# A change to a kernel

A Trainium2 kernel in raw Bass. Each change is traced through the code before it is run; then its result is given, and at the end why.

## The inputs

The reference program's inputs, by name, type and shape:

~~~text
L0_attn_x: float32 [8, 1024, 256]
L0_attn_A: float32 [256, 16, 16]
L0_attn_Bm: float32 [256, 16]
L0_attn_Cm: float32 [256, 16]
L0_attn_Dm: float32 [256]
L0_attn_ln_w: float32 [256]
L0_attn_ln_b: float32 [256]
L0_attn_W_out: float32 [256, 256]
L0_attn_b_out: float32 [256]
L0_ffn_router_weight: float32 [8, 256]
L0_ffn_correction_bias: float32 [8]
L0_ffn_w_gate: float32 [8, 256, 128]
L0_ffn_w_up: float32 [8, 256, 128]
L0_ffn_w_down: float32 [8, 128, 256]
L0_ffn_sw_gate: float32 [256, 128]
L0_ffn_sw_up: float32 [256, 128]
L0_ffn_sw_down: float32 [128, 256]
L1_attn_w_qkv: float32 [768, 256]
L1_attn_w_o: float32 [256, 256]
L1_ffn_wg: float32 [256, 8]
L1_ffn_w1: float32 [8, 256, 1024]
L1_ffn_b1: float32 [8, 1024]
L1_ffn_w2: float32 [8, 1024, 256]
L1_ffn_b2: float32 [8, 256]
~~~

## The kernel

This version passes the check below. Parts that the changes do not touch are left out, as marked.

~~~python
import concourse.bass as bass
from concourse import mybir
from contextlib import ExitStack
class Steps:
    def __init__(self, eng, sem):
        self.eng, self.sem, self.n, self.trip, self.per, self.base, self.first = eng, sem, 0, None, 0, 0, 0
    def mark(self, ins):
        ins.then_inc(self.sem, 1)
        self.n += 1
    def value(self):
        return self.n if self.trip is None else self.trip * self.per + (self.n - self.first * self.per)
    def settle(self):
        self.eng.wait_ge(self.sem, self.value())
    def run(self, ins):
        self.mark(ins)
        self.settle()
    def enter(self, trip, per, first=0):
        self.trip, self.per, self.base, self.first = trip, per, self.n, first
    def leave(self, trips):
        assert self.n == self.base + self.per, (self.n, self.base, self.per)
        self.n, self.trip = self.base + self.per * trips, None
# ... lines 22 to 24 left out
):
    f32, f32r, bf16 = mybir.dt.float32, mybir.dt.float32r, mybir.dt.bfloat16
    u32, i32 = mybir.dt.uint32, mybir.dt.int32
    ALU, ACT, AX = mybir.AluOpType, mybir.ActivationFunctionType, mybir.AxisListType
    ds = bass.ds
    P = 128
    NB, S, D = x_in.shape
    TB = S // P
    NT = NB * TB
    N = NB * S
# ... lines 35 to 37 left out
    DK = D // P
    E, _, I = wg_in.shape
# ... lines 40 to 42 left out
    ROW = D + 2
    Q0 = 2 * NT + E
    CAP = 2 * N // E
    CT = CAP // P
    TRASH = Q0 * P
# ... lines 48 to 55 left out
    disp = nc.dram_tensor("dispatched", [TRASH + 2 * N, ROW], f32).ap()
    yexp = nc.dram_tensor("expert_rows", [2 * N + Q0 * P, D], f32).ap()
    y_h = yexp[0:2 * N, :].rearrange("(h t p k) d -> h p t k d", p=P, t=4, k=2)
    disp1 = disp[0:E * CAP, :].rearrange("(n t p) c -> n p t c", p=P, t=4)
    NBLK = E * CT // 4
    ctx = ExitStack()
    with ctx:
        def sb(name, shape, dt=f32, c=ctx):
            return c.enter_context(nc.sbuf_tensor(name, shape, dt))
# ... lines 65 to 67 left out
        def sem(name):
            if name not in sems:
                sems[name] = ctx.enter_context(nc.semaphore(name))
            return sems[name]
# ... lines 72 to 85 left out
        gates = sb("gates", [P, NT, 2])
        slot_u = sb("slot_u", [P, NT, 2], u32)
# ... lines 88 to 100 left out
        gt = ub[:, :, 0:NT]
        gm = ub[:, :, NT:2 * NT].rearrange("p (r c) t -> p r t c", c=CG)
        kev = vb[0:CG, :, 0:P]
        cB.close()
        yb = sb("yb", [P, NT, D])
        rdiff = sb("rdiff", [P, NT])
        valid1 = sb("valid1", [P, NT, 2])
        gates1 = sb("gates1", [P, NT, 2])
        vq1 = sb("vq1", [P, E * CT])
        tq1 = sb("tq1", [P, E * CT])
# ... lines 111 to 115 left out
        xn = sb("xn", [P, NT, ROW], f32, cX)
# ... lines 117 to 142 left out
        rt = [sb(f"rt{i}", [P, NT, E], f32, cQ) for i in range(7)]
        mb = sb("mb", [P, NT, E], bf16, cQ)
        r1 = [sb(f"r1_{i}", [P, NT, 2], f32, cQ) for i in range(6)]
        iq = sb("iq", [P, Q0], f32, cQ)
        iq128 = sb("iq128", [P, Q0], f32, cQ)
        trq = sb("trq", [P, Q0], f32, cQ)
        nvq = sb("nvq", [P, Q0], f32, cQ)
        i64 = sb("i64", [P, NT], f32, cQ)
        se = [sb(f"se{i}", [P, E], f32, cQ) for i in range(6)]
        cQ.close()
        th = sb("th", [P, TR, CG, P], f32, cS)
        vst = sb("vst", [P, 2, P], f32, cS)
        hb = sb("hb", [P, 2, CG, NT], f32, cS)
        cS.close()
        woT = sb("woT", [P, DK, D], f32, cE1)
        wvT = sb("wvT", [P, DK, D], f32, cE1)
        waT = sb("waT", [P, DK, D], f32, cE1)
        cM = ExitStack()
        wdn = sb("wdn", [P, E, D], f32, cM)
        er = sb("er", [P, 2, 4, ROW], f32, cM)
        eT = sb("eT", [P, 2, DK, P], f32, cM)
        esg = sb("esg", [P, 2, I], f32, cM)
        eh = sb("eh", [P, 2, I], f32, cM)
        ehT = sb("ehT", [P, 2, P], f32, cM)
        ey = sb("ey", [P, 2, 4, D], f32, cM)
        wraw = sb("wraw", [P, 3, DK, D], f32, cM)
        cM.close()
        cE = ExitStack()
        xg = sb("xg", [P, 4, D], f32, cE)
        xs4 = sb("xs4", [P, 4, D], f32, cE)
        z4 = sb("z4", [P, 4, D], f32, cE)
        n4 = sb("n4", [P, 4, D], f32, cE)
        pair = sb("pair", [P, 2, DK, 4 * P], f32, cE)
        xT4, gT4 = pair[:, 0, :, :], pair[:, 1, :, :]
        vrep = pair[:, :, :, :].rearrange("p a k c -> p (a k c)").rearrange("p (k b m) -> p k b m", k=DK, b=NB)
        sl4 = sb("sl4", [P, 4 * P], f32, cE)
        hT4 = sb("hT4", [P, 4 * P], f32, cE)
        nT = sb("nT", [P, 2, DK, 2 * P], f32, cE)
        wg1 = sb("wg1", [P, DK, E], f32, cE)
        bo_r = sb("bo_r", [33, D], f32r, cE)
        bo_h = sb("bo_h", [33, D], f32r, cE)
        one_r = sb("one_r", [33, P], f32r, cE)
        xsum = sb("xsum", [P, DK, NB, TB // 2], f32, cE)
        xtot = sb("xtot", [P, DK, NB], f32, cE)
        val = sb("val", [P, DK, NB], f32, cE)
        est = sb("est", [P, 4, 6], f32, cE)
        emv = sb("emv", [P, 4, 2], f32, cE)
        evar = sb("evar", [P, 2, 4], f32, cE)
# ... lines 191 to 197 stand in the diff
        pos1s = sb("pos1s", [P, NT], f32, cE)
        carry = sb("carry", [P, 2, E], f32, cE)
        one64 = sb("one64", [P, E * TB], f32, cE)
        slot1 = sb("slot1", [P, NT, 2], u32, cE)
        f64 = [sb(f"f64_{i}", [P, NT], f32, cE) for i in range(3)]
        g64 = z4[:, :, :].rearrange("p a d -> p (a d)")[:, 0:NT * E].rearrange("p (t e) -> p t e", e=E)
        t128 = sb("t128", [P, E, CT], f32, cE)
        c8 = sb("c8", [P, E], f32, cE)
        cE.close()
        cE1.close()
        cX.close()
        cF = ExitStack()
        hTh = sb("hTh", [P, HK, 4 * P], f32r, cF)
        hTl = sb("hTl", [P, HK, 4 * P], f32r, cF)
        hf = sb("hf", [P, 2, 4 * P], f32, cF)
        w1h = sb("w1h", [P, 2, DK, H], f32r, cF)
        w1l = sb("w1l", [P, 2, DK, H], f32r, cF)
        w2h = sb("w2h", [P, 2, HK, D], f32r, cF)
        w2l = sb("w2l", [P, 2, HK, D], f32r, cF)
        wr = sb("wr", [P, HK * D], f32, cF)
        fr = sb("fr", [P, 2, 4, ROW], f32, cF)
        fTh = sb("fTh", [P, DK, 4 * P], f32r, cF)
        fTl = sb("fTl", [P, DK, 4 * P], f32r, cF)
        fy = sb("fy", [P, 4, D], f32, cF)
        b1c = sb("b1c", [P, E, HK], f32, cF)
        b2r = sb("b2r", [P, 2, D], f32, cF)
        cF.close()
        cO = ExitStack()
        ol = sb("ol", [P, 2, 4, 2, D], f32, cO)
        oo = sb("oo", [P, 2, 4, D], f32, cO)
        cO.close()
        bank = [pb(f"bank{i}", [P, 512]) for i in range(8)]
        def view(i, pat, **k):
            return bank[i][:, :].rearrange(pat, **k)
        LV = 7
        chunks = []
        for lv in range(LV):
            gr = 512 // ((1 << lv) + P)
            chunks += [(lv, g, min(gr, NG - g)) for g in range(0, NG, gr)]
        def level(lv):
            return [(n, g, gr) for n, (l, g, gr) in enumerate(chunks) if l == lv]
        def before(n):
            lv, g, gr = chunks[n]
# ... lines 241 to 252 left out
        disp_fill = disp[0:TRASH, :].rearrange("(a p) c -> p a c", p=P)
        @block.sync
        def _(sp):
# ... lines 256 to 258 left out
            with nc.allow_non_contiguous_dma(reason="small"):
# ... lines 260 to 283 left out
                toep = bass.AP(kpad.tensor, 0, [[CG * 2 * P, NG], [1, P], [2 * P, CG], [1, P]])
# ... lines 285 to 295 left out
                disp0 = disp[0:TRASH, :].rearrange("(u a p) c -> u p a c", p=P, a=4)
# ... lines 297 to 316 left out
                sp.wait_ge(sem("att_add"), NB)
# ... lines 318 to 338 left out
        def _(pool):
# ... lines 340 to 346 left out
            nc.gpsimd.affine_select(out=ident[:, :], in_=ident[:, :], compare_op=ALU.not_equal, fill=1.0, base=0,
                                    pattern=[[-1, P]], channel_multiplier=1).then_inc(sem("consts"), 1)
            nc.gpsimd.affine_select(out=flip[:, :], in_=flip[:, :], compare_op=ALU.not_equal, fill=1.0, base=1 - P,
                                    pattern=[[1, P]], channel_multiplier=1).then_inc(sem("consts"), 1)
            nc.gpsimd.affine_select(out=tri[:, :], in_=tri[:, :], compare_op=ALU.is_gt, fill=0.0, base=0,
                                    pattern=[[1, P]], channel_multiplier=-1).then_inc(sem("consts"), 1)
            nc.gpsimd.affine_select(out=mask8[:, :], in_=mask8[:, :], compare_op=ALU.is_ge, fill=0.0, base=0,
                                    pattern=[[-ST, CG]], channel_multiplier=1).then_inc(sem("consts"), 1)
            pool.wait_ge(sem("consts"), 4)
            nc.gpsimd.affine_select(out=mask8[:, :], in_=mask8[:, :], compare_op=ALU.is_gt, fill=0.0, base=ST,
                                    pattern=[[ST, CG]], channel_multiplier=-1).then_inc(sem("consts"), 1)
            io = dict(allow_small_or_imprecise_dtypes=True)
            nc.gpsimd.iota(part[:, :], [[0, 1]], base=0, channel_multiplier=1, **io).then_inc(sem("consts"), 1)
            nc.gpsimd.iota(iota8[:, :], [[1, E]], base=0, channel_multiplier=0, **io).then_inc(sem("consts"), 1)
            nc.gpsimd.iota(w8[:, :], [[-1, E]], base=E, channel_multiplier=0, **io).then_inc(sem("consts"), 1)
            nc.gpsimd.iota(xn[:, :, D:D + 1], [[2 * P, NT], [0, 1]], base=0, channel_multiplier=2, **io).then_inc(sem("consts"), 1)
            for b in range(NB):
                pool.wait_ge(sem("ln0_var"), b + 1)
                nc.gpsimd.tensor_tensor(rstd[:, b % 2, :], vare[:, b % 2, :], half_neg[:, :], ALU.pow).then_inc(sem("ln0_rstd"), 1)
            pool.wait_ge(sem("logits0"), 1)
            pool.wait_ge(sem("xn_done"), NB)
            nc.gpsimd.iota(iq[:, :], [[1, Q0]], base=0, channel_multiplier=0, **io).then_inc(sem("iotas"), 1)
            nc.gpsimd.iota(iq128[:, :], [[P, Q0]], base=0, channel_multiplier=0, **io).then_inc(sem("iotas"), 1)
            nc.gpsimd.iota(trq[:, :], [[P, Q0]], base=2 * N, channel_multiplier=1, **io).then_inc(sem("iotas"), 1)
            nc.gpsimd.iota(i64[:, :], [[P, NT]], base=0, channel_multiplier=0, **io).then_inc(sem("iotas"), 1)
            nc.gpsimd.memset(hs[:, :, :, 0], 0.0).then_inc(sem("states"), 1)
            pool.wait_ge(sem("routed0"), 1)
            pool.wait_ge(sem("xn_done"), NB)
            pool.wait_ge(sem("filled0"), 16 * (Q0 // 2))
            for i in range(NT):
                for k in range(2):
                    nc.gpsimd.indirect_dma_start(disp, bass.IndirectOffsetOnAxis(ap=slot_u[:, i, k:k + 1], axis=0),
                                                 xn[:, i, :], None).then_inc(sem("dispatched0"), 16)
            pool.wait_ge(sem("dispatched0"), 16 * 2 * NT)
            pool.sem_inc(sem("scattered0"), 1)
            with pool.Fori(0, Q0 // 8) as t:
                for r in range(2):
                    pool.wait_ge(sem("e_idxu"), t * 2 + (r + 1))
                    for a in range(4):
                        pool.wait_ge(sem("ey"), t * 8 + (4 * r + a + 1))
                        pool.sem_inc(sem("pool_passed"), 1)
                        nc.gpsimd.indirect_dma_start(yexp, bass.IndirectOffsetOnAxis(ap=eidx[:, r, a, :], axis=0), ey[:, r, a, :], None).then_inc(sem(f"e_out{r}"), 16)
            for r in range(2):
                pool.wait_ge(sem(f"e_out{r}"), 64 * (Q0 // 8))
            pool.sem_inc(sem("e_stored"), 1)
# ... lines 392 to 397 stand in the diff
            def pows(k, n):
                pool.wait_ge(sem(("z_var", "x1_var")[k]), n + 1)
# ... lines 400 to 408 stand in the diff
                nc.gpsimd.tensor_tensor(xg[:, :, :], xg[:, :, :], xn[:, 4 * n:4 * n + 4, 0:D], ALU.add).then_inc(sem("xg_sum"), 1)
                if n >= 5:
                    put1((n - 5) // 2, (n - 5) % 2)
                if n + 1 < 2 * NB:
                    pows(0, n + 1)
# ... lines 414 to 423 stand in the diff
                src = (w1_v, w2_v)[k][ds(e, 1)].rearrange("o p k h -> p (o k) h")
                pool.dma_start(wr[:, :].rearrange("p (k h) -> p k h", k=(DK, HK)[k]), src).then_inc(sem("wr_in"), 16)
            def split(k, e, r):
                hi, lo = ((w1h, w1l), (w2h, w2l))[k]
                pool.wait_ge(sem("wr_in"), e * 32 + 16 * (k + 1))
                pool.sem_inc(sem("pool_passed"), 1)
                fl = "p a b -> p (a b)"
                nc.gpsimd.tensor_copy(hi[:, r, :, :].rearrange(fl), wr[:, :]).then_inc(sem("w_split"), 1)
                pool.wait_ge(sem("w_split"), e * 4 + 2 * k + 1)
                nc.gpsimd.tensor_tensor(lo[:, r, :, :].rearrange(fl), wr[:, :], hi[:, r, :, :].rearrange(fl), ALU.subtract).then_inc(sem("w_split"), 1)
                pool.wait_ge(sem("w_split"), e * 4 + 2 * k + 2)
                pool.sem_inc(sem("pool_passed"), 1)
            def load_b(e, r):
                pool.dma_start(b2r[:, r, :], b2_in[ds(e, 1), :].rearrange("o d -> (o d)").partition_broadcast(P)).then_inc(sem("b2_in"), 16)
            def put2(n):
                pool.wait_ge(sem("fy"), n + 1)
                pool.sem_inc(sem("pool_passed"), 1)
                for j in range(4):
                    nc.gpsimd.indirect_dma_start(yexp, bass.IndirectOffsetOnAxis(ap=idxu[:, j, :], axis=0), fy[:, j, :], None).then_inc(sem("f_out"), 16)
            pool.wait_ge(sem("att_add"), NB)
            load_w(0, 0, 0)
            split(0, 0, 0)
            load_w(1, 0, 0)
            load_b(0, 0)
            split(1, 0, 0)
            def expert(e, r, last=False):
                put2(e * 4)
                if not last:
                    load_w(0, e + 1, 1 - r)
                    load_b(e + 1, 1 - r)
                put2(e * 4 + 1)
                if not last:
                    split(0, e + 1, 1 - r)
                    load_w(1, e + 1, 1 - r)
                put2(e * 4 + 2)
                if not last:
                    split(1, e + 1, 1 - r)
                put2(e * 4 + 3)
            with pool.Fori(0, E // 2 - 1) as t:
                for r in range(2):
                    expert(t * 2 + r, r)
            expert(E - 2, 0)
            expert(E - 1, 1, True)
# ... lines 467 to 469 left out
        def _(act):
# ... lines 471 to 476 left out
            act.wait_ge(sem("v0"), 1)
            nc.scalar.activation(vb[:, :, P - 1:P], bank[7][:, 2 * NG:3 * NG].unsqueeze(2), ACT.Copy).then_inc(sem("v_first"), 1)
            def ln_part(b, h):
                if h == TB // 2:
                    act.wait_ge(sem("ln0_rows"), b + 1)
                    nc.scalar.activation(xn[:, b * TB:(b + 1) * TB, 0:D], nst[:, b % 2, :, :], ACT.Copy).then_inc(sem("xn_done"), 1)
# ... lines 483 to 488 left out
            def store_chunk(n):
                lv, g, gr = chunks[n]
                m = 1 << lv
                if n == level(LV - 1)[0][0]:
                    act.wait_ge(sem("v_done"), n)
                    nc.scalar.activation(vv[:, :, m:P], vb[:, :, m:P], ACT.Copy).then_inc(sem("v_half"), 1)
                    nc.scalar.activation(vv[:, :, P:P + 1], bc[:, NG:2 * NG].unsqueeze(2), ACT.Copy).then_inc(sem("v_half"), 1)
# ... lines 496 to 560 left out
            def end_copy(n):
# ... lines 562 to 565 left out
                nc.scalar.activation(xs4[:, :, :], xn[:, ds(n * 4, 4), 0:D], ACT.Copy).then_inc(sem("xs4"), 1)
# ... lines 567 to 584 left out
            def end_rows(n):
                act.wait_ge(sem("n4"), n + 1)
                act.sem_inc(sem("act_passed"), 1)
                nc.scalar.activation(xn[:, ds(n * 4, 4), 0:D], n4[:, :, :], ACT.Copy).then_inc(sem("xn1"), 1)
            def end_nT(n, b, r):
                for j in range(2):
                    act.wait_ge(sem("nT_ps"), n * 2 + (j + 1))
                    if not isinstance(n, int) or n >= 1:
                        act.wait_ge(sem("lg_ps"), n * 2 + (j - 1))
                        act.wait_ge(sem("nT"), n * 4)
                    act.sem_inc(sem("act_passed"), 1)
                    for k in range(DK):
                        nc.scalar.activation(nT[:, j, k, :], bank[6][:, k * 2 * P:(k + 1) * 2 * P], ACT.Copy,
                                             accum_out=xsum[:, k, ds(b, 1), 2 * r + j]).then_inc(sem("nT"), 1)
# ... lines 599 to 664 left out
        def _(pe):
# ... lines 666 to 720 left out
            last.then_inc(sem("v0"), 1)
# ... lines 722 to 751 left out
            for g in range(NG):
                if g >= 4:
                    pe.wait_ge(sem("g_used"), g - 3)
                nc.tensor.matmul(bank[3 + g % 4][:, :].rearrange("p (t c) -> p t c", c=CG), pt[:, g, :], xn[:, :, g * CG:(g + 1) * CG],
# ... lines 756 to 766 left out
            def out_pair(u, h2):
                t = u * 2 + h2
                for r in range(2):
# ... lines 770 to 776 left out
                    for l in range(CG):
                        last = nc.tensor.matmul(bank[6 + r][:, l * NT:(l + 1) * NT], th[:, 2 * h2 + r, l, :],
                                                xn[:, :, ds(t * 2 * CG + (r * CG + l), 1)].rearrange("p i o -> p (i o)"),
# ... lines 780 to 797 left out
            def expert_registers(name):
# ... lines 799 to 801 left out
                def value(a):
                    return bass.RuntimeValue.of_register_unchecked(regs[a + 3], min_val=0, max_val=E - 1)
# ... lines 804 to 897 left out
            def end_router(n, b, r):
                for j in range(2):
                    pe.wait_ge(sem("n4"), n + 1)
                    if not isinstance(n, int) or n or j:
                        pe.wait_ge(sem("nT"), n * 4 + 2 * j)
# ... lines 903 to 906 left out
                    pe.wait_ge(sem("nT"), n * 4 + (2 * j + 2))
                    if j == 0 and not (isinstance(b, int) and b == 0):
                        pe.wait_ge(sem("slot1" if r else "lg1"), b)
                    for a in range(2):
                        o = (4 * r + 2 * j + a) * E
                        for k in range(DK):
                            last = nc.tensor.matmul(bank[7][:, o:o + E], nT[:, j, k, a * P:(a + 1) * P], wg1[:, k, :], start=(k == 0), stop=(k == DK - 1))
# ... lines 914 to 948 left out
            pe.wait_ge(sem("xtot"), 1)
            for m in range(DK):
                for k in range(DK):
                    last = nc.tensor.matmul(bank[4][:, m * NB:(m + 1) * NB], wvT[:, k, m * P:(m + 1) * P], xtot[:, k, :],
# ... lines 953 to 957 left out
                    pe.wait_ge(sem("att_add"), b - 1)
# ... lines 959 to 998 left out
            pe.wait_ge(sem("att_add"), NB)
# ... lines 1000 to 1008 left out
        def _(dve):
# ... lines 1010 to 1012 left out
            st = Steps(dve, sem("dve_steps"))
# ... lines 1014 to 1017 left out
            w.run(v.tensor_tensor(ub[:, :, P:].rearrange("p g (l m) -> p g l m", l=CG), a_in.unsqueeze(2).broadcast_to(full),
                                  mask8[:, :].unsqueeze(1).unsqueeze(3).broadcast_to(full), ALU.mult))
# ... lines 1020 to 1022 left out
            w.mark(v.tensor_copy(ub[:, :, P - 1], bc[:, 0:NG]))
            fb = [P, NG, CG]
            w.run(v.tensor_tensor(bbd[:, :, :], bc[:, 0:NG].unsqueeze(2).broadcast_to(fb), mask8[:, :].unsqueeze(1).broadcast_to(fb), ALU.mult))
            dve.sem_inc(sem("bc"), 1)
            def ln_stats(b):
                r = b % 2
                dve.wait_ge(sem(f"x_in{r}"), b // 2 * 16 + 16)
                for j in range(TB):
                    st.mark(v.bn_stats(bst[:, r, j, :], xl[:, r, j, :]))
                st.settle()
                for j in range(TB):
                    st.mark(v.bn_aggr(mv[:, r, j, :], bst[:, r, j, :]))
# ... lines 1035 to 1037 left out
            def ln_rows(b):
# ... lines 1039 to 1043 left out
                for j in range(TB):
                    st.mark(v.tensor_scalar(nst[:, r, j, :], xl[:, r, j, :], mv[:, r, j, 0:1], rstd[:, r, j:j + 1],
                                            ALU.subtract, ALU.mult))
# ... lines 1047 to 1063 left out
            def bce(ap):
                return ap.unsqueeze(1).broadcast_to([P, NT, E])
            def bct(ap):
                return ap.unsqueeze(2).broadcast_to([P, NT, E])
            def first_max(m, oh, tmp, val, key):
                c.run(v.reduce_max(val, m, AX.X))
# ... lines 1070 to 1072 left out
                c.run(v.tensor_tensor(tmp, tmp, bce(w8[:, :]), ALU.mult))
                yield
                c.run(v.reduce_max(key, tmp, AX.X))
# ... lines 1076 to 1079 left out
            def routing():
# ... lines 1081 to 1087 left out
                c.mark(v.tensor_tensor(hi[:, :, :, 0], pair[:, :, :, 0], pair[:, :, :, 1], ALU.max))
# ... lines 1089 to 1092 left out
                c.mark(v.tensor_tensor(a[:, :, :].rearrange(fl), hi[:, :, 0, 0], hi[:, :, 1, 0], ALU.max))
                c.mark(v.tensor_tensor(b[:, :, :].rearrange(fl), hi[:, :, 0, 0], hi[:, :, 1, 0], ALU.min))
# ... lines 1095 to 1100 left out
                c.run(v.tensor_tensor(e_[:, :, 0], a[:, :, 0], a[:, :, 1], ALU.is_ge))
                yield
                c.run(v.tensor_scalar(e_[:, :, 1], e_[:, :, 0], -1.0, 1.0, ALU.mult, ALU.add))
                yield
                c.run(v.tensor_tensor(t3[:, :, :].rearrange("p t (g k) -> p (t g) k", g=2), sc[:, :, :].rearrange("p t (g k) -> p (t g) k", g=2),
                                      e_[:, :, :].rearrange(fl).unsqueeze(2).broadcast_to([P, 2 * NT, G2]), ALU.mult))
# ... lines 1107 to 1110 left out
                c.run(v.scalar_tensor_tensor(out=t3[:, :, :], in0=oh0[:, :, :], scalar=-BIG, in1=t3[:, :, :], op0=ALU.mult, op1=ALU.add))
                yield
                yield from first_max(t3[:, :, :], oh1[:, :, :], t6[:, :, :], top, key)
                c.run(v.tensor_scalar(xn[:, :, D + 1], key, -1.0, float(E), ALU.mult, ALU.add))
# ... lines 1115 to 1119 left out
                for k, oh in enumerate((oh0, oh1)):
                    c.run(v.tensor_tensor(t6[:, :, :], oh[:, :, :], sg[:, :, :], ALU.mult))
                    yield
                    c.run(v.tensor_reduce(r1[5][:, :, k], t6[:, :, :], AX.X, ALU.add))
# ... lines 1124 to 1130 left out
                for k in range(2):
                    c.run(v.tensor_tensor(gates[:, :, k], r1[5][:, :, k], a[:, :, 1], ALU.mult))
# ... lines 1133 to 1144 left out
                c.run(v.tensor_tensor_scan(out=flat(run), data0=flat(one), data1=flat(tot), initial=0.0, op0=ALU.mult, op1=ALU.add))
                yield
                cnt, tiles, ends, starts, tmp8, base8 = se
                c.run(v.tensor_copy(cnt[:, :], flat(run).rearrange(et, e=E)[:, :, NT - 1]))
                yield
                c.run(v.tensor_tensor(flat(run), flat(run), flat(tot), ALU.subtract))
                yield
                dve.wait_ge(sem("iotas"), 4)
                c.run(v.tensor_tensor(flat(tot).rearrange(et, e=E), cnt[:, :].unsqueeze(2).broadcast_to([P, E, NT]),
                                      i64[:, :].unsqueeze(1).broadcast_to([P, E, NT]), ALU.is_gt))
                yield
                c.run(v.tensor_reduce(tiles[:, :], flat(tot).rearrange(et, e=E), AX.X, ALU.add))
# ... lines 1157 to 1159 left out
                c.run(v.tensor_tensor_scan(out=ends[:, :], data0=tmp8[:, :], data1=tiles[:, :], initial=0.0, op0=ALU.mult, op1=ALU.add))
                yield
                c.run(v.tensor_tensor(starts[:, :], ends[:, :], tiles[:, :], ALU.subtract))
                yield
                c.run(v.tensor_scalar(base8[:, :], starts[:, :], float(P), None, ALU.mult))
# ... lines 1165 to 1169 left out
                for k, oh in enumerate((oh0, oh1)):
                    c.run(v.tensor_tensor(oh[:, :, :], oh[:, :, :], t6[:, :, :], ALU.mult))
                    yield
                    c.run(v.tensor_reduce(r1[5][:, :, k], oh[:, :, :], AX.X, ALU.add))
# ... lines 1174 to 1178 left out
                c.run(v.tensor_tensor(q8[:, :, :], iq[:, :].unsqueeze(2).broadcast_to(qe), ends[:, :].unsqueeze(1).broadcast_to(qe), ALU.is_ge))
                yield
                c.run(v.tensor_reduce(ef[:, :], q8[:, :, :], AX.X, ALU.add))
                yield
                c.run(v.tensor_scalar(ef[:, :], ef[:, :], float(E - 1), None, ALU.min))
# ... lines 1184 to 1188 left out
                c.run(v.tensor_tensor(q8[:, :, :], ef[:, :].unsqueeze(2).broadcast_to(qe), iota8[:, :].unsqueeze(1).broadcast_to(qe), ALU.is_equal))
                yield
                c.run(v.tensor_tensor(q8[:, :, :], q8[:, :, :], tmp8[:, :].unsqueeze(1).broadcast_to(qe), ALU.mult))
                yield
                c.run(v.tensor_reduce(nvq[:, :], q8[:, :, :], AX.X, ALU.add))
                yield
                c.run(v.tensor_tensor(nvq[:, :], nvq[:, :], iq128[:, :], ALU.subtract))
# ... lines 1196 to 1198 left out
                c.run(v.tensor_tensor(tq[:, :], vq[:, :], trq[:, :], ALU.mult))
                yield
                c.run(v.tensor_tensor(tq[:, :], trq[:, :], tq[:, :], ALU.subtract))
# ... lines 1202 to 1233 left out
            for g in range(NG + 1):
                if g < NG:
# ... lines 1236 to 1238 left out
                    v.tensor_tensor(gm[:, g % 2, :, :], bank[3 + g % 4][:, :].rearrange("p (t c) -> p t c", c=CG),
                                    mask8[:, :].unsqueeze(1).broadcast_to([P, NT, CG]), ALU.mult).then_inc(sem("g_used"), 1)
                if g >= 1:
                    dve.wait_ge(sem("g_used"), g)
                    v.tensor_reduce(gt[:, g - 1, :], gm[:, (g - 1) % 2, :, :], AX.X, ALU.add).then_inc(sem("gt"), 1)
            dve.wait_ge(sem("states"), TB)
            def spread(t):
                for r in range(2):
                    if not isinstance(t, int):
                        dve.wait_ge(sem("y_ps"), t * 2 + (r - 1))
                    sh = [P, CG, NT]
                    v.tensor_tensor(hb[:, r, :, :], hs[:, ds(t * 2 + r, 1), :, :].rearrange("p o b t -> p o (b t)").broadcast_to(sh),
                                    mask8[:, :].unsqueeze(2).broadcast_to(sh), ALU.mult).then_inc(sem("hb"), 1)
# ... lines 1252 to 1258 left out
            def numbers(u, r, t):
# ... lines 1260 to 1262 left out
                z.run(v.tensor_tensor(idx[:, :], idx[:, :], vq[:, ds(u * 4, 4)], ALU.mult))
                z.run(v.tensor_tensor(eidx[:, r, :, 0], idx[:, :], tq[:, ds(u * 4, 4)], ALU.add))
                dve.sem_inc(sem("e_idxu"), 1)
            def expert0(q, a, t, parts=(0, 1)):
                loop = not isinstance(q, int)
                r = a % 2
                if 0 in parts:
# ... lines 1270 to 1272 left out
                    v.tensor_tensor(eh[:, r, :], bank[2 + r][:, I:2 * I], esg[:, r, :], ALU.mult).then_inc(sem("eh"), 1)
                if 1 in parts and (loop or q >= 2):
                    b = (a - 2) % 8
                    half, u = b // 4, (t - 1 if a < 2 else t) * 2 + b // 4
                    if b % 4 == 0:
                        dve.wait_ge(sem(f"er_in{half}"), t * 16 + 16)
                        if loop:
                            dve.wait_ge(sem(f"e_out{half}"), t * 64)
                        numbers(u, half, t)
                    dve.wait_ge(sem("ey_ps"), q - 1)
                    v.tensor_copy(ey[:, half, b % 4, :], bank[6 + r][:, 0:D]).then_inc(sem("ey"), 1)
# ... lines 1284 to 1295 left out
            def stats(k, n):
                for a in range(4):
                    y.mark(v.bn_stats(est[:, a, :], row(n, a)))
                y.settle()
                dve.sem_inc(sem("dve_passed"), 1)
                for a in range(4):
                    y.mark(v.bn_aggr(emv[:, a, :], est[:, a, :]))
                y.settle()
                y.run(v.tensor_scalar(evar[:, k, :], emv[:, :, 1], EPS, None, ALU.add))
                dve.sem_inc(sem(("z_var", "x1_var")[k]), 1)
            def norm(k, n, dst):
                dve.wait_ge(sem(("z_rstd", "x1_rstd")[k]), n + 1)
                if not isinstance(n, int) or n >= 1:
                    if k == 0:
                        dve.wait_ge(sem("zT_ps"), n)
                    else:
                        dve.wait_ge(sem("nT_ps"), n * 2)
                        dve.wait_ge(sem("xn1"), n)
                for a in range(4):
                    y.mark(v.tensor_scalar(dst[:, a, :], row(n, a), emv[:, a, 0:1], erstd[:, k, a:a + 1], ALU.subtract, ALU.mult))
                y.settle()
                dve.sem_inc(sem(("z4", "n4")[k]), 1)
            def end_hidden(n):
                dve.wait_ge(sem("sl4"), n + 1)
                if not isinstance(n, int) or n >= 1:
                    dve.wait_ge(sem("o_ps"), n)
                v.tensor_tensor(hT4[:, :], sl4[:, :], bank[3][:, :], ALU.mult).then_inc(sem("hT4"), 1)
            def end_experts(n, b, r):
                dve.wait_ge(sem("xg_sum"), n + 1)
                dve.wait_ge(sem(f"yl_in{r}"), b * 16 + 16)
                for k in range(2):
                    for a in range(4):
                        y.mark(v.scalar_tensor_tensor(out=xg[:, a, :], in0=yl[:, r, a, k, :], scalar=gates[:, ds(n * 4 + a, 1), k],
                                                      in1=xg[:, a, :], op0=ALU.mult, op1=ALU.add))
                    y.settle()
            def end_sum(n):
                dve.wait_ge(sem("o_ps"), n + 1)
                for h in range(2):
                    y.mark(v.tensor_tensor(yb[:, ds(n * 4 + 2 * h, 2), :].rearrange("p a d -> p (a d)"),
                                           xg[:, 2 * h:2 * h + 2, :].rearrange("p a d -> p (a d)"), bank[4 + h][:, :], ALU.add))
                y.settle()
                dve.sem_inc(sem("x1_sum"), 1)
            s3 = [P, TB, E]
            def be(ap):
                return ap.unsqueeze(1).broadcast_to(s3)
            def bt(ap):
                return ap.unsqueeze(2).broadcast_to(s3)
            def pick(m, oh, tmp, val, key):
                y.run(v.reduce_max(val, m, AX.X))
                y.run(v.tensor_tensor(tmp, m, bt(val), ALU.is_equal))
                y.run(v.tensor_tensor(tmp, tmp, be(w8[:, :]), ALU.mult))
# ... lines 1347 to 1353 stand in the diff
                dve.sem_inc(sem("lg1"), 1)
                pick(lg1[:, :, :], o0, qa, v0, key0)
                y.run(v.scalar_tensor_tensor(out=lg1[:, :, :], in0=o0, scalar=-BIG, in1=lg1[:, :, :], op0=ALU.mult, op1=ALU.add))
                pick(lg1[:, :, :], o1, qa, v1, key1)
                y.mark(v.tensor_tensor(rdiff[:, ds(b * TB, TB)], v1, v0, ALU.subtract))
                y.mark(v.tensor_copy(oh1s[:, ds(b * TB, TB), :], o1))
                y.mark(v.tensor_copy(key1s[:, ds(b * TB, TB)], key1))
                y.mark(v.tensor_copy(mb1[:, 0, :, :], o0))
                y.run(v.tensor_copy(mb1[:, 1, :, :], o1))
                dve.sem_inc(sem("mb1"), 1)
            et3 = "p (e t) -> p e t"
            def end_slots(b):
                dve.wait_ge(sem("rk_ps"), b + 1)
                w = TB * E
                for k, oh in enumerate((o0, o1)):
                    tot, run = qa, qb
                    ft, fn = (x.rearrange("p t e -> p (t e)") for x in (tot, run))
                    y.run(v.tensor_copy(ft.rearrange(et3, e=E), bank[7][:, P + 2 * w + k * w:P + 3 * w + k * w].rearrange("p (t e) -> p e t", e=E)))
                    y.run(v.tensor_tensor_scan(out=fn, data0=one64[:, :], data1=ft, initial=0.0, op0=ALU.mult, op1=ALU.add))
                    y.run(v.tensor_tensor(ft, fn, ft, ALU.subtract))
# ... lines 1374 to 1389 stand in the diff
            NORM = 13
            PICK = 5
            def end_step(b, r, last=False):
                n = b * 2 + r
                if not last:
                    stats(0, n + 1)
                end_experts(n, b, r)
                if not last:
                    norm(0, n + 1, z4)
                if r == 1 and not (isinstance(b, int) and b == 0):
                    end_choose(b - 1)
                if r == 0 and not (isinstance(b, int) and b <= 1):
                    end_slots(b - 2)
                end_sum(n)
                stats(1, n)
# ... lines 1405 to 1411 stand in the diff
            y.run(v.memset(hT4[0:33, 0:D], 0.0))
            y.run(v.tensor_copy(bo_r[:, :], hT4[0:33, 0:D]))
            y.mark(v.tensor_copy(bo_r[0:1, :], bo[0:1, :]))
            y.run(v.tensor_copy(bo_h[:, :], bo[0:33, :]))
            y.run(v.tensor_tensor(bo_r[32:33, :], bo[32:33, :], bo_h[32:33, :], ALU.subtract))
            y.run(v.memset(hT4[0:33, 0:P], 1.0))
            y.run(v.tensor_copy(one_r[:, :], hT4[0:33, 0:P]))
            dve.sem_inc(sem("bo_r"), 1)
            stats(0, 0)
            norm(0, 0, z4)
            end_hidden(0)
# ... lines 1423 to 1429 stand in the diff
                    end_step(b, r)
            y.leave(NB - 3)
            for r in range(2):
                end_step(NB - 1, r, r == 1)
# ... lines 1434 to 1454 stand in the diff
            dve.wait_ge(sem("val_ps"), 1)
            y.run(v.tensor_copy(val[:, :, :].rearrange("p k b -> p (k b)"), bank[4][:, 0:DK * NB]))
            y.run(v.tensor_copy(vrep[:, :, :, :].rearrange("p k b m -> p (k b) m"), val[:, :, :].rearrange("p k b -> p (k b)").unsqueeze(2).broadcast_to([P, DK * NB, P])))
            dve.sem_inc(sem("vrep"), 1)
            for b in range(NB):
                dve.wait_ge(sem("att_ps"), b + 1)
# ... lines 1461 to 1466 stand in the diff
            u = st
            def low(n, r, w):
                dve.wait_ge(sem("fTh"), n * 2 + 2)
                for k in range(DK):
                    v.tensor_tensor(fTl[:, k, :], bank[k][:, :], fTh[:, k, :], ALU.subtract).then_inc(sem("fTl"), 1)
                dve.wait_ge(sem(f"fr_in{r}"), w)
                u.run(v.tensor_tensor(idf[:, r, :], fr[:, r, :, D + 1], ef[:, ds(n * 4, 4)], ALU.is_equal))
                u.run(v.tensor_tensor(idf[:, r, :], idf[:, r, :], fr[:, r, :, D], ALU.add))
                dve.sem_inc(sem("f_idx"), 1)
                u.run(v.tensor_tensor(idf[:, r, :], idf[:, r, :], vq1[:, ds(n * 4, 4)], ALU.mult))
                u.run(v.tensor_tensor(idf[:, r, :], idf[:, r, :], tq1[:, ds(n * 4, 4)], ALU.add))
            def hidden(n):
                if not isinstance(n, int) or n >= 1:
                    dve.wait_ge(sem("f_ps"), n)
                for j in range(HK):
                    dve.wait_ge(sem("hf"), n * HK + (j + 3))
                    u.run(v.tensor_copy(hTh[:, j, :], hf[:, j % 2, :]))
                    v.tensor_tensor(hTl[:, j, :], hf[:, j % 2, :], hTh[:, j, :], ALU.subtract).then_inc(sem("h_lo"), 1)
            def results(e, n, r, par):
                dve.wait_ge(sem("f_ps"), n + 1)
                dve.wait_ge(sem("b2_in"), e * 16 + 16)
                if not isinstance(n, int) or n >= 1:
                    dve.wait_ge(sem("f_out"), n * 64)
                for h in range(2):
                    u.mark(v.tensor_tensor(fy[:, 2 * h:2 * h + 2, :], bank[4 + 2 * par + h][:, :].rearrange("p (a d) -> p a d", a=2),
                                           b2r[:, r, :].unsqueeze(1).broadcast_to([P, 2, D]), ALU.add))
                u.run(v.tensor_copy(idxu[:, :, 0], idf[:, par, :]))
                dve.sem_inc(sem("fy"), 1)
                dve.sem_inc(sem("fy_free"), 1)
            def block2(e, r, jb, last=False):
                n = e * 4 + jb
                hidden(n)
                if not last:
                    low(n + 1, (jb + 1) % 2, e * 32 + 16 * ((jb + 1) // 2 + 1))
                results(e, n, r, jb % 2)
            dve.wait_ge(sem("fT_ps"), 1)
            low(0, 0, 16)
            first = (HK + 4 + 3)
            with dve.Fori(0, E // 2 - 1) as t:
                u.enter(t, 8 * first, 0)
                for r in range(2):
                    for jb in range(4):
                        block2(t * 2 + r, r, jb)
# ... lines 1510 to 1514 left out
            u.run(v.tensor_tensor(gates1[:, :, :], gates1[:, :, :], valid1[:, :, :], ALU.mult))
            def output(t, r):
# ... lines 1517 to 1520 left out
                for a in range(4):
                    u.mark(v.scalar_tensor_tensor(out=oo[:, r, a, :], in0=ol[:, r, a, 0, :], scalar=gates1[:, ds(n * 4 + a, 1), 0],
                                                  in1=row(n, a), op0=ALU.mult, op1=ALU.add))
                u.settle()
                for a in range(4):
                    u.mark(v.scalar_tensor_tensor(out=oo[:, r, a, :], in0=ol[:, r, a, 1, :], scalar=gates1[:, ds(n * 4 + a, 1), 1],
                                                  in1=oo[:, r, a, :], op0=ALU.mult, op1=ALU.add))
# ... lines 1528 to 1558 left out
~~~

## The check

Each version is built for the chip and then run in the instruction-level simulator with its race detector on. The run must end, and the outputs must be finite and agree with the reference within bounds. A version can fail by a data race, a semaphore race, a deadlock, NaN or inf, wrong values, a read of memory that it has not written, or a refusal by the build. The simulator fills memory that was never written with NaN and refuses most reads of bytes that still belong to an earlier tile.

## Change 1, to the kernel above

~~~diff
--- before.py
+++ after.py
@@ -191,7 +191,7 @@
         erstd = sb("erstd", [P, 2, 4], f32, cE)
         lg1 = sb("lg1", [P, TB, E], f32, cE)
         q1 = [sb(f"q1_{i}", [P, TB, E], f32, cE) for i in range(9)]
-        k1 = [sb(f"k1_{i}", [P, TB], f32, cE) for i in range(8)]
+        k1 = [sb(f"k1_{i}", [P, TB], f32, cE) for i in range(9)]
         mb1 = sb("mb1", [P, 2, TB, E], bf16, cE)
         oh1s = sb("oh1s", [P, NT, E], f32, cE)
         key1s = sb("key1s", [P, NT], f32, cE)
@@ -392,6 +392,7 @@
             nc.gpsimd.memset(one64[:, :], 1.0).then_inc(sem("consts1"), 1)
             nc.gpsimd.memset(carry[:, :, :], 0.0).then_inc(sem("consts1"), 1)
             nc.gpsimd.iota(f64[2][:, :], [[P, NT]], base=TRASH, channel_multiplier=1, **io).then_inc(sem("consts1"), 1)
+            nc.gpsimd.iota(f64[1][:, :], [[P, NT]], base=TRASH + N, channel_multiplier=1, **io).then_inc(sem("consts1"), 1)
             nc.gpsimd.iota(t128[:, :, :], [[0, E], [P, CT]], base=0, channel_multiplier=1, **io).then_inc(sem("consts1"), 1)
             nc.gpsimd.iota(tq1[:, :], [[P, E * CT]], base=2 * N, channel_multiplier=1, **io).then_inc(sem("consts1"), 1)
             nc.gpsimd.iota(ef[:, 0:E * CT], [[1, E], [0, CT]], base=0, channel_multiplier=0, **io).then_inc(sem("consts1"), 1)
@@ -400,9 +401,12 @@
                 nc.gpsimd.tensor_tensor(erstd[:, k, :], evar[:, k, :], half_neg[:, 0:4], ALU.pow).then_inc(sem(("z_rstd", "x1_rstd")[k]), 1)
             def put1(b, half):
                 pool.wait_ge(sem("slot1"), b + 1)
+                if half == 0 and b:
+                    pool.wait_ge(sem("dispatched1"), 16 * 2 * TB * b)
                 for i in range(b * TB + half * 4, b * TB + half * 4 + 4):
-                    nc.gpsimd.indirect_dma_start(disp, bass.IndirectOffsetOnAxis(ap=slot1[:, i, 0:1], axis=0),
-                                                 xn[:, i, :], None).then_inc(sem("dispatched1"), 16)
+                    for k in range(2):
+                        nc.gpsimd.indirect_dma_start(disp, bass.IndirectOffsetOnAxis(ap=slot1[:, i, k:k + 1], axis=0),
+                                                     xn[:, i, :], None).then_inc(sem("dispatched1"), 16)
             pows(0, 0)
             for n in range(2 * NB):
                 pool.wait_ge(sem("xg_in"), 16 * (n + 1))
@@ -414,10 +418,6 @@
                 pows(1, n)
             for n in range(2 * NB - 1, 2 * NB + 4):
                 put1((n - 4) // 2, n % 2)
-            pool.wait_ge(sem("slot1_second"), 1)
-            for i in range(NT):
-                nc.gpsimd.indirect_dma_start(disp, bass.IndirectOffsetOnAxis(ap=slot1[:, i, 1:2], axis=0),
-                                             xn[:, i, :], None).then_inc(sem("dispatched1"), 16)
             pool.wait_ge(sem("dispatched1"), 16 * 2 * NT)
             pool.sem_inc(sem("dispatch1_done"), 1)
             def load_w(k, e, r):
@@ -1347,7 +1347,7 @@
                 y.run(v.reduce_max(key, tmp, AX.X))
                 y.run(v.tensor_tensor(oh, be(w8[:, :]), bt(key), ALU.is_equal))
             o0, o1, qa, qb, qc, qd = (x[:, :, :] for x in q1[0:6])
-            v0, v1, key0, key1, ps0, va = (x[:, :] for x in k1[0:6])
+            v0, v1, key0, key1, ps0, va, vb1, pos1, slot_b = (x[:, :] for x in k1[0:9])
             def end_choose(b):
                 dve.wait_ge(sem("lg_ps"), b * 4 + 4)
                 y.run(v.tensor_copy(lg1[:, :, :].rearrange("p t e -> p (t e)"), bank[7][:, 0:TB * E]))
@@ -1374,16 +1374,25 @@
                     y.run(v.tensor_tensor(qc, bank[7][:, P + k * w:P + (k + 1) * w].rearrange("p (t e) -> p t e", e=E), ft.rearrange("p (e t) -> p t e", e=E), ALU.add))
                     y.run(v.tensor_tensor(qc, qc, be(carry[:, k, :]), ALU.add))
                     y.run(v.tensor_tensor(qc, qc, oh, ALU.mult))
-                    dst = ps0 if k == 0 else pos1s[:, ds(b * TB, TB)]
-                    y.mark(v.tensor_reduce(dst, qc, AX.X, ALU.add))
+                    y.mark(v.tensor_reduce(ps0 if k == 0 else pos1, qc, AX.X, ALU.add))
                     y.run(v.tensor_tensor(carry[:, k, :], carry[:, k, :], fn.rearrange(et3, e=E)[:, :, TB - 1], ALU.add))
-                y.run(v.tensor_scalar(va, ps0, float(CAP), None, ALU.is_lt))
+                y.run(v.tensor_tensor(qc, o1, be(carry[:, 0, :]), ALU.mult))
+                y.mark(v.tensor_scalar(va, ps0, float(CAP), None, ALU.is_lt))
+                y.run(v.tensor_reduce(vb1, qc, AX.X, ALU.add))
                 y.mark(v.tensor_copy(valid1[:, ds(b * TB, TB), 0], va))
-                y.run(v.tensor_scalar(key0, key0, -float(CAP), float(E * CAP), ALU.mult, ALU.add))
+                y.run(v.tensor_tensor(vb1, vb1, pos1, ALU.add))
+                y.mark(v.tensor_scalar(key0, key0, -float(CAP), float(E * CAP), ALU.mult, ALU.add))
+                y.run(v.tensor_scalar(vb1, vb1, float(CAP), None, ALU.is_lt))
+                y.mark(v.tensor_scalar(slot_b, key1s[:, ds(b * TB, TB)], -float(CAP), float(E * CAP + CAP - 1), ALU.mult, ALU.add))
                 y.run(v.tensor_tensor(ps0, ps0, key0, ALU.add))
-                y.run(v.tensor_tensor(ps0, ps0, f64[2][:, ds(b * TB, TB)], ALU.subtract))
-                y.run(v.tensor_tensor(ps0, ps0, va, ALU.mult))
-                y.run(v.tensor_tensor(slot1[:, ds(b * TB, TB), 0], ps0, f64[2][:, ds(b * TB, TB)], ALU.add))
+                y.mark(v.tensor_copy(pos1s[:, ds(b * TB, TB)], pos1))
+                y.run(v.tensor_tensor(slot_b, slot_b, pos1, ALU.subtract))
+                y.mark(v.tensor_tensor(ps0, ps0, f64[2][:, ds(b * TB, TB)], ALU.subtract))
+                y.run(v.tensor_tensor(slot_b, slot_b, f64[1][:, ds(b * TB, TB)], ALU.subtract))
+                y.mark(v.tensor_tensor(ps0, ps0, va, ALU.mult))
+                y.run(v.tensor_tensor(slot_b, slot_b, vb1, ALU.mult))
+                y.mark(v.tensor_tensor(slot1[:, ds(b * TB, TB), 0], ps0, f64[2][:, ds(b * TB, TB)], ALU.add))
+                y.run(v.tensor_tensor(slot1[:, ds(b * TB, TB), 1], slot_b, f64[1][:, ds(b * TB, TB)], ALU.add))
                 dve.wait_ge(sem("xn1"), b * 2 + 2)
                 y.run(v.tensor_scalar(xn[:, ds(b * TB, TB), D + 1], key1s[:, ds(b * TB, TB)], -1.0, float(E), ALU.mult, ALU.add))
                 dve.sem_inc(sem("slot1"), 1)
@@ -1405,7 +1414,7 @@
                 if not last:
                     end_hidden(n + 1)
                 norm(1, n, n4)
-            dve.wait_ge(sem("consts1"), 6)
+            dve.wait_ge(sem("consts1"), 7)
             dve.wait_ge(sem("ey"), Q0)
             y.run(v.memset(one64[:, :].rearrange(et3, e=E)[:, :, 0], 0.0))
             dve.wait_ge(sem("shared_in"), 64)
@@ -1423,7 +1432,7 @@
             for b in range(2):
                 for r in range(2):
                     end_step(b, r)
-            per = 2 * (2 * NORM + 10) + (1 + 2 * PICK + 1 + 5) + (2 * 8 + 8)
+            per = 2 * (2 * NORM + 10) + (1 + 2 * PICK + 1 + 5) + (2 * 8 + 18)
             with dve.Fori(2, NB - 1) as b:
                 y.enter(b, per, 2)
                 for r in range(2):
@@ -1434,21 +1443,15 @@
             end_slots(NB - 2)
             end_choose(NB - 1)
             end_slots(NB - 1)
-            y.run(v.tensor_tensor(g64, oh1s[:, :, :], carry[:, 0, :].unsqueeze(1).broadcast_to([P, NT, E]), ALU.mult))
-            y.run(v.tensor_reduce(f64[0][:, :], g64, AX.X, ALU.add))
-            y.run(v.tensor_tensor(pos1s[:, :], pos1s[:, :], f64[0][:, :], ALU.add))
-            y.run(v.tensor_scalar(valid1[:, :, 1], pos1s[:, :], float(CAP), None, ALU.is_lt))
-            y.run(v.tensor_scalar(key1s[:, :], key1s[:, :], -float(CAP), float(E * CAP), ALU.mult, ALU.add))
-            y.run(v.tensor_scalar(f64[2][:, :], f64[2][:, :], float(N), None, ALU.add))
-            y.run(v.tensor_tensor(pos1s[:, :], pos1s[:, :], key1s[:, :], ALU.add))
-            y.run(v.tensor_tensor(pos1s[:, :], pos1s[:, :], f64[2][:, :], ALU.subtract))
-            y.run(v.tensor_tensor(pos1s[:, :], pos1s[:, :], valid1[:, :, 1], ALU.mult))
-            y.run(v.tensor_tensor(slot1[:, :, 1], pos1s[:, :], f64[2][:, :], ALU.add))
-            dve.sem_inc(sem("slot1_second"), 1)
-            y.run(v.tensor_tensor(c8[:, :], carry[:, 0, :], carry[:, 1, :], ALU.add))
-            y.run(v.tensor_tensor(vq1[:, :].rearrange("p (e t) -> p e t", e=E), t128[:, :, :], c8[:, :].unsqueeze(2).broadcast_to([P, E, CT]), ALU.is_lt))
-            y.run(v.tensor_tensor(t128[:, :, :].rearrange("p e t -> p (e t)"), vq1[:, :], tq1[:, :], ALU.mult))
-            y.run(v.tensor_tensor(tq1[:, :], tq1[:, :], t128[:, :, :].rearrange("p e t -> p (e t)"), ALU.subtract))
+            tq3 = tq1[:, :].rearrange("p (e t) -> p e t", e=E)
+            vq3 = vq1[:, :].rearrange("p (e t) -> p e t", e=E)
+            ct8 = [P, E, CT]
+            y.mark(v.tensor_scalar(c8[:, :], carry[:, 1, :], -1.0, float(CAP), ALU.mult, ALU.add))
+            y.run(v.tensor_tensor(vq3, t128[:, :, :], carry[:, 0, :].unsqueeze(2).broadcast_to(ct8), ALU.is_lt))
+            y.run(v.tensor_tensor(t128[:, :, :], t128[:, :, :], c8[:, :].unsqueeze(2).broadcast_to(ct8), ALU.is_ge))
+            y.run(v.tensor_tensor(vq3, vq3, t128[:, :, :], ALU.max))
+            y.run(v.tensor_tensor(t128[:, :, :], vq3, tq3, ALU.mult))
+            y.run(v.tensor_tensor(tq3, tq3, t128[:, :, :], ALU.subtract))
             dve.wait_ge(sem("nT"), 8 * NB)
             y.run(v.tensor_reduce(xtot[:, :, :].rearrange("p k b -> p (k b)"), xsum[:, :, :, :].rearrange("p k b j -> p (k b) j"), AX.X, ALU.add))
             dve.sem_inc(sem("xtot"), 1)
@@ -1461,6 +1464,10 @@
                 rows_ = yb[:, b * TB:(b + 1) * TB, :]
                 v.tensor_tensor(rows_, rows_, bank[5 + b % 2][:, 0:D].unsqueeze(1).broadcast_to([P, TB, D]), ALU.add).then_inc(sem("att_add"), 1)
             dve.sem_inc(sem("sg_diff"), 1)
+            y.run(v.tensor_tensor(g64, oh1s[:, :, :], carry[:, 0, :].unsqueeze(1).broadcast_to([P, NT, E]), ALU.mult))
+            y.run(v.tensor_reduce(f64[0][:, :], g64, AX.X, ALU.add))
+            y.run(v.tensor_tensor(pos1s[:, :], pos1s[:, :], f64[0][:, :], ALU.add))
+            y.run(v.tensor_scalar(valid1[:, :, 1], pos1s[:, :], float(CAP), None, ALU.is_lt))
             dve.sem_inc(sem("h_lo"), 2)
             dve.sem_inc(sem("fTl"), 2)
             dve.sem_inc(sem("fy_free"), 2)
~~~

### Trace

**Step 1. Hunks in order.**
- `k1` grows from 8 to 9 tiles, 32 bytes per partition.
- Pool adds an iota into `f64[1]` with a `consts1` increment.
- `put1` sends both choices and waits on `dispatched1` between batches. The final loop of second choices goes, with its wait on `slot1_second`.
- `vb1`, `pos1`, `slot_b` are named from `k1[6:9]`.
- `end_slots` computes `slot1[..., 1]` as well.
- The `consts1` wait goes from 6 to 7; `per` ends in `2 * 8 + 18`.
- The tail's second-choice block goes, and `vq1`/`tq1` are built from two comparisons.
- Four DVE instructions (`g64`, `f64[0]`, `pos1s`, `valid1[:, :, 1]`) now stand after the `att_add` loop.

**Step 2. Constants.** The `consts1` increments printed are one64, carry, f64[2], f64[1], t128, tq1, ef: seven, equal to the wait. `f64[1]` holds TRASH + N + 128t + p, the value the old code reached by adding N. With N rows, the last index is TRASH + 2N - 1, inside `disp`, which has TRASH + 2N rows.

**Step 3. Step count in `end_slots`.** Each k has copy, scan, subtract, add, add, mult, reduce, carry: 8. The rest: qc, va, vb1, valid1 copy, vb1 add, key0, vb1 compare, slot_b, ps0, pos1s copy, slot_b, ps0, slot_b, ps0, slot_b, slot1 column 0, slot1 column 1, xn: 18. This matches `2 * 8 + 18`, so `leave` holds.

**Step 4. Marks without a settle.** The Vector page says same-engine read after write needs a semaphore. Does any `mark` feed the very next `run`? `mark(key0)` is followed by the vb1 compare, whose settle counts both; `ps0 + key0` comes after. `mark(slot_b)` is followed by a run on ps0, then slot_b is read. `mark(ps0 - f64[2])` pairs with a run on slot_b. `mark(c8)` pairs with the vq3 compare, and t128 reads c8 after that settle. The reduce into `pos1` is settled by the carry run. Each pair touches different data.

**Step 5. Do the slots mean the right thing?** key is E - e, so slot_b = e*CAP + CAP - 1 - pos1: seconds fill from the back. vb1 tests pos1 + carry0 < CAP, with carry0 including this batch, so a second lies at or above every first issued so far. A later first at ps0 = CAP - 1 - pos1 may overwrite it; then total0 > ps0 gives pos1 + total0 >= CAP, and the final `valid1` drops that second. The mask keeps rows below carry0 or at and above CAP - carry1, exactly the rows that are filled. Holes hold finite earlier rows and go to the unique trash indices in `tq1`. Values agree.

**Step 6. Order of those overwrites.** Batch b, half 0 waits `dispatched1` >= 16*2*TB*b. With TB = 8, b = 1 waits 256: two halves of 4 rows times 2 choices times 16. The middle b = 4 waits 1024; the last, b = NB - 1, waits all previous batches. Only those DMAs have been issued, so the full count means landed. Within one batch, destinations are distinct. The schedule ends with (NB-3,1), (NB-2,0), (NB-2,1), (NB-1,0), (NB-1,1), so every batch is sent once and the total is 16*2*NT.

**Step 7. Lifetimes of o1 and key1s.** `end_slots(b-2)` runs at r = 0, before `end_choose(b-1)` at r = 1 replaces o1. At the tail the order is slots NB-2, choose NB-1, slots NB-1. The moved read `be(carry[:, 0, :])` follows the k = 0 carry settle. No printed wait on `slot1_second` is left.

**Step 8. The four moved instructions.** They read `oh1s`, `carry`, `pos1s` and write `g64` (inside `z4`), `f64[0]`, `pos1s`, all allocated in `cE`. `cE`, `cE1` and `cX` close before `cF` is filled, so `cF` tiles reuse those bytes from the base of `xn`. What opens the `cF` tiles to writers? Pool has `pool.wait_ge(sem("att_add"), NB)` and then `load_w(0, 0, 0)`; sp and pe have the same wait. In the old code every `cE` access on DVE came before the last `att_add`. Now four come after it, and nothing makes Pool or SP wait for them before their first loads. The `h_lo`, `fTl` and `fy_free` increments after them gate only the consumers of those semaphores, not `wr`, `w1h`, `w2h` or the `fr` loads.

**Step 9. Do the bytes overlap?** With D = 256 and NT = 64, xn takes 66048 bytes, `cE1`'s three tiles 6144, so with nothing else between them `cE` starts at 72192, z4 at 80384 and oh1s near 111264, with pos1s, carry and f64 in the next few KiB. `cF` depends on HK, whose line is left out.
- HK = 4: `cF` ends at about 80064, just below z4, with no overlap.
- HK = 8: hTh, hTl 32768, hf 4096, four weight tiles 65536, wr to 110592, fr 110592 to 118848. z4 is inside w2h and oh1s, pos1s, carry, f64 are inside fr.

Which fits? Single `wr`, `fTh` and `fy` beside a 65536-byte `yb` suggest a phase short of space, which favours HK = 8 (about 133 KB plus yb, under 208 KiB). The phase-wide wait on the last `att_add` also suggests that `cF` reaches live `cE` tiles such as `vrep`. Hidden tiles between xn and `cE` could shift this, and that part stays open.

**Step 10. Does the move also break `valid1`?** It is persistent and is read by the `gates1` multiply much later on DVE after a settle. That use closes.

**Step 11. Weighing.** The slot arithmetic, counts and DRAM ordering hold. The riskiest place is the late read of `oh1s`, `carry` and `pos1s` and the write of `g64` after `att_add` reaches NB, where `fr` and weight loads may start on the same bytes. The lost ordering is certain and the overlap is likely but not proven. A data race is the forecast, and a pass is the alternative if HK is 4.

Verdict before the run: it fails with a data race (chance of passing: 37 in 100).

### Result

The version failed with a data race.

~~~text
RaceCondition: Single-core race (core 0)
WRITE(wr) without proper synchronization with prior op WRITE(z4) which is DVE instruction #1950, but this WRITE is only synchronized with DVE instructions through #1949. The current op is SDMA packets on SWDGE queue 0 (qPoolDynamic) engines 0,1,2,3,4,5,6,7,8,9,10,11,12,13,14,15 (#392 on engine 0).
Prior Instruction I-11459 : DVE TensorTensor out=[dt.float32@z4_set:[[1024, 128], [1, 512]]] in=[dt.float32@oh1s_set:[[512, 128], [1, 512]], dt.float32@carry_set:[[16, 128], [0, 64], [1, 8]]] op=AluOpType.mult  update:S[dve_steps]++1
Current Instruction I-1325 :  PL DMACopy wait:S[att_add]>=8 out=[dt.float32@wr_set:[[2048, 128], [1024, 2], [1, 1024]]] in=[dt.float32@in_L1_ffn_w1_dram_set:[[1024, 128], [131072, 2], [1, 1024]]] queue=qPoolDynamic mode=Copy oob_is_err=True cce_op=AluOpType.bypass single_packet=False ant_dge_precooked=False  update:S[wr_in]+=16
~~~

## Trying a fix

Step 8 found this. DVE #1950 is the moved `g64` write; the `wr` load's `att_add` >= 8 covers DVE only through #1949. Its 1024-element rows give HK = 8, settling step 9. All four moved instructions must settle before the final `att_add`; after `vrep` delays nothing PE needs.

~~~diff
--- before.py
+++ after.py
@@ -1460,4 +1460,8 @@
             y.run(v.tensor_copy(vrep[:, :, :, :].rearrange("p k b m -> p (k b) m"), val[:, :, :].rearrange("p k b -> p (k b)").unsqueeze(2).broadcast_to([P, DK * NB, P])))
             dve.sem_inc(sem("vrep"), 1)
+            y.run(v.tensor_tensor(g64, oh1s[:, :, :], carry[:, 0, :].unsqueeze(1).broadcast_to([P, NT, E]), ALU.mult))
+            y.run(v.tensor_reduce(f64[0][:, :], g64, AX.X, ALU.add))
+            y.run(v.tensor_tensor(pos1s[:, :], pos1s[:, :], f64[0][:, :], ALU.add))
+            y.run(v.tensor_scalar(valid1[:, :, 1], pos1s[:, :], float(CAP), None, ALU.is_lt))
             for b in range(NB):
                 dve.wait_ge(sem("att_ps"), b + 1)
@@ -1465,8 +1469,4 @@
                 v.tensor_tensor(rows_, rows_, bank[5 + b % 2][:, 0:D].unsqueeze(1).broadcast_to([P, TB, D]), ALU.add).then_inc(sem("att_add"), 1)
             dve.sem_inc(sem("sg_diff"), 1)
-            y.run(v.tensor_tensor(g64, oh1s[:, :, :], carry[:, 0, :].unsqueeze(1).broadcast_to([P, NT, E]), ALU.mult))
-            y.run(v.tensor_reduce(f64[0][:, :], g64, AX.X, ALU.add))
-            y.run(v.tensor_tensor(pos1s[:, :], pos1s[:, :], f64[0][:, :], ALU.add))
-            y.run(v.tensor_scalar(valid1[:, :, 1], pos1s[:, :], float(CAP), None, ALU.is_lt))
             dve.sem_inc(sem("h_lo"), 2)
             dve.sem_inc(sem("fTl"), 2)
~~~

Each moved instruction settles on `dve_steps` before DVE issues any `att_add` addition, so the waits for NB cover the accesses to `z4`, `oh1s`, `carry`, `f64[0]` and `pos1s`. The total of steps and the space are unchanged, and `vrep` lies in `pair`, apart from `g64`. The remaining risk is a fault in the new dispatch order or values that the race hid; the slot arithmetic and the waits printed argue against one. Chance of passing: 88 in 100.

The patched version passed the check.

The run confirms the new order under the check; the patched version was not run on a chip. It cures the fault and gives up the overlap of these four instructions with the opened phase. "delays nothing PE needs" is false: PE waits on `att_add`, whose first increment now follows them. "settling step 9" goes too far: it settles HK, not the offsets. "All four moved instructions must settle before the final `att_add`" is also more than the message proves: it shows an overlap for `z4` alone, which the first two instructions touch, and whether `f64[0]` and `pos1s` lie under a tile of `cF` stays open.

## Why change 1 failed

The rule comes from the code: tiles of `cF` reuse the bytes of closed `cE`, and the wait for NB `att_add` increments opens them to writers. Before the change, all four computations settled ahead of that loop.

A chip would be exposed too: nothing orders the product against the first `w1` load. The Trainium skill's page "Trainium Architecture — The Big Picture" states that the engines synchronize only through semaphores, and the wait before that load counts no increment made after the product. How often damage appears was not measured.

The trace in hindsight. Step 8 decided it, with the right gate and the right late instructions. Step 9's placement is false: "z4 is inside w2h and oh1s, pos1s, carry, f64 are inside fr". The message has `wr` overlapping `z4`. By the trace's own offsets `wr` spans 102400 to 110592, so `z4`, 4096 bytes long, must start above 98304, not at 80384. `oh1s` lies 30880 bytes beyond the start of `z4`, so past the end of `fr` at 118848. Step 9 did admit that hidden tiles could shift the sum, and its preference for HK = 8 was right. In step 4, "Each pair touches different data" is too broad, since the `pos1s` copy and the `slot_b` subtraction both read `pos1`; two reads are harmless. The recounts of 18 instructions, 7 constants and waits of 256 and 1024 hold. The patched version keeps the changed slot scheme and passes, which supports step 5's reading of it.

To carry over. When instructions move past the last increment of a semaphore that opens a phase reusing their memory, list every scratch tile and view they touch, and check that each access to reused bytes completes before that increment, or that another wait orders the new users of those bytes after it.
